# First version of a graph-convolution, residual and layer-norm kernel in raw Bass: degree histogram and lookup, dense row pass, and sorted-edge gather, segment-sum and scatter pipeline

A Trainium2 kernel in raw Bass, reviewed for correctness before it was run.

## The reference

~~~python
import numpy as np
import jax
import jax.numpy as jnp
def _softmax(x, axis=-1):
    return jax.nn.softmax(x, axis=axis)
def _gelu(x):
    return jax.nn.gelu(x, approximate=True)
def _silu(x):
    return jax.nn.silu(x)
def _sigmoid(x):
    return jax.nn.sigmoid(x)
def _layernorm(x, axis=-1, eps=1e-05):
    m = jnp.mean(x, axis=axis, keepdims=True)
    v = jnp.var(x, axis=axis, keepdims=True)
    return (x - m) / jnp.sqrt(v + eps)
def _scatter_add(tgt, idx, src, axis=0):
    return tgt.at[idx].add(src)
def _segment_sum(src, seg, n):
    return jax.ops.segment_sum(src, seg, n)
kernel_name = 'mk_gnn_resnorm_d1_gnn_r64_321fbf'
def setup_inputs(seed: int=0):
    np.random.seed(seed)
    _w = jnp.asarray
    def _rec_inputs():
        import jax
        import jax.numpy as jnp
        _gk = jax.random.key(seed)
        x = -0.000202 + 1 * jax.random.normal(jax.random.fold_in(_gk, 1), (100000, 256), jnp.float32)
        src = jax.random.randint(jax.random.fold_in(_gk, 2), (25000,), 0, 100000, jnp.int32)
        dst = jnp.minimum((100000 * jax.random.uniform(jax.random.fold_in(_gk, 3), (25000,)) ** 2.0).astype(jnp.int32), 99999)
        _o = jnp.argsort(dst, stable=True)
        src = src[_o]
        dst = dst[_o]
        return (x, src, dst)
    x, src, dst = _rec_inputs()
    def _L0_gnn_setup():
        import jax, jax.numpy as jnp
        import numpy as np
        N_NODES = 25000
        N_EDGES = 6250
        D = 256
        key = jax.random.key(seed)
        k1, k2, k3, k4, k5 = jax.random.split(key, 5)
        feat = jax.random.normal(k1, (N_NODES, D), dtype=jnp.float32)
        src = jax.random.randint(k2, (N_EDGES,), 0, N_NODES, dtype=jnp.int32)
        dst = jax.random.randint(k3, (N_EDGES,), 0, N_NODES, dtype=jnp.int32)
        a = float(np.sqrt(6.0 / (D + D)))
        W1 = jax.random.uniform(k4, (D, D), minval=-a, maxval=a, dtype=jnp.float32)
        W2 = jax.random.uniform(k5, (D, D), minval=-a, maxval=a, dtype=jnp.float32)
        b = jnp.zeros((D,), dtype=jnp.float32)
        return {'feat': feat, 'W1': W1, 'W2': W2, 'b': b, 'src': src, 'dst': dst}
    _L0_gnn_all = _L0_gnn_setup()
    _L0_gnn_in = {k: v for k, v in _L0_gnn_all.items() if k in ('W1', 'W2', 'b')}
    del _L0_gnn_all
    return {'x': x, 'src': src, 'dst': dst, 'L0_gnn_W1': _L0_gnn_in['W1'], 'L0_gnn_W2': _L0_gnn_in['W2'], 'L0_gnn_b': _L0_gnn_in['b']}
def reference(x, src, dst, L0_gnn_W1, L0_gnn_W2, L0_gnn_b):
    import jax
    import jax.numpy as jnp
    def _L0_gnn_ref(feat, W1, W2, b, src, dst):
        import jax, jax.numpy as jnp
        import numpy as np
        N_NODES = 25000
        N_EDGES = 6250
        D = 256
        n = feat.shape[0]
        ones = jnp.ones(src.shape[0], dtype=feat.dtype)
        out_deg = jnp.maximum(jax.ops.segment_sum(ones, src, num_segments=n), 1.0)
        in_cnt = jax.ops.segment_sum(ones, dst, num_segments=n)
        t1 = feat @ W1
        msg = t1[src] + feat[src] * feat[dst] @ W2
        scale = jnp.sqrt(out_deg[src]) * jnp.sqrt(out_deg[dst])
        msg = msg / scale[:, None]
        agg = jax.ops.segment_sum(msg, dst, num_segments=n)
        embed = jnp.where(in_cnt[:, None] > 0, t1 + agg, jnp.zeros_like(t1))
        embed = embed + b
        embed = jax.nn.leaky_relu(embed, negative_slope=0.01)
        norm = jnp.linalg.norm(embed, axis=1, keepdims=True)
        embed = embed / jnp.maximum(norm, 1e-12)
        return embed
    x = _layernorm(x + _L0_gnn_ref(x, L0_gnn_W1, L0_gnn_W2, L0_gnn_b, src, dst), axis=-1)
    return x
_drawn_inputs = setup_inputs
def setup_inputs(seed=0):
    import zlib
    import numpy as np
    out = dict(_drawn_inputs(seed))
    spreads = {'L0_gnn_b': (0.0, 0.1)}
    factors = {}
    for name, (base, spread) in spreads.items():
        noise = np.random.default_rng([zlib.crc32(name.encode()), seed]).standard_normal(out[name].shape)
        drawn = base * np.exp(spread * noise) if base else spread * noise
        out[name] = jnp.asarray(drawn.astype(out[name].dtype))
    for name, factor in factors.items():
        out[name] = (out[name] * factor).astype(out[name].dtype)
    return out
~~~

## The kernel

A first version; none has passed the check yet.

The kernel first writes LayerNorm(x + c) for every row, where c is the normalised leaky bias that a node with no incoming edge receives. It then recomputes the rows that have incoming edges and overwrites them. Out-degrees come from one-hot fp16 matmuls into a PSUM histogram, and their square roots go to a DRAM table that is looked up per edge. Edges are sorted by destination, so each tile of 128 edges is summed with a match matrix plus a carry from the tile before, pushed through W1 and W2, normalised, and scattered only by the last edge of each destination. All five engines run hand-synchronised software pipelines.

~~~python
def gnn_resnorm(nc, x, src, dst, w1, w2, b, out):
    from contextlib import ExitStack
    import concourse.bass as bass
    from concourse import mybir
    F32, F16, I32 = mybir.dt.float32, mybir.dt.float16, mybir.dt.int32
    ALU = mybir.AluOpType
    ACT = mybir.ActivationFunctionType
    P = 128
    N, D = x.shape
    E = src.shape[0]
    KB = D // P
    TILES = -(-E // P)
    TOP = P
    REST = TILES - TOP
    E_LAST = E - (TILES - 1) * P
    HI = -(-N // P)
    HH = HI // 2
    TABLE = P * HI
    PAD_SRC = TABLE - 1
    PAD_DST = 150000
    SKIP = 1 << 18
    LN_EPS = 1e-5
    SLOPE = 0.01
    R = 8
    ROWS = P * R
    CHUNKS = N // ROWS
    LEFT = N - CHUNKS * ROWS
    RL = 7
    PL = LEFT // RL
    STEPS = CHUNKS + 1
    NX = 6
    D0 = 2
    DPASSES = (CHUNKS - D0) // NX
    D1 = D0 + DPASSES * NX
    LK = TILES // STEPS
    assert HI == 2 * HH and PL * RL == LEFT and LK * STEPS == TILES
    ER = 8
    EPASSES = TILES // ER - 1
    E0 = 4
    E1 = E0 + ER * EPASSES
    G0 = ER
    G1 = G0 + ER * EPASSES
    AHEAD = 4
    SCATTER_LAG = 8
    x_chunks = x[0:CHUNKS * ROWS, :].rearrange("(c p r) d -> c p (r d)", p=P, r=R)
    o_chunks = out[0:CHUNKS * ROWS, :].rearrange("(c p r) d -> c p (r d)", p=P, r=R)
    x_left = x[CHUNKS * ROWS:N, :].rearrange("(p r) d -> p (r d)", r=RL)
    o_left = out[CHUNKS * ROWS:N, :].rearrange("(p r) d -> p (r d)", r=RL)
    table = nc.dram_tensor("degree_root_table", (TABLE, 1), F32).ap()
    keys = nc.dram_tensor("edge_keys", (1 + TILES * P,), F32).ap()
    ctx = ExitStack()
    with ctx:
        def sb(name, shape, dt=F32):
            return ctx.enter_context(nc.sbuf_tensor(name, shape, dt))
        def pb(name, shape, dt=F32):
            return ctx.enter_context(nc.psum_tensor(name, shape, dt))
        def sem(name):
            return ctx.enter_context(nc.semaphore(name))
        def sems(name, n):
            return [sem(f"{name}{k}") for k in range(n)]
        ident = sb("ident", [P, P])
        iota_i = sb("iota_i", [P, HI], I32)
        iota_h = sb("iota_h", [P, HI], F16)
        w_sb = sb("w_sb", [P, 2, KB, D])
        brow = sb("brow", [1, D])
        ones = sb("ones", [1, P])
        eps = sb("eps", [P, 1])
        minus1 = sb("minus1", [1, 1])
        cst = sb("cst", [P, 1, D])
        bb = sb("bb", [P, D])
        cjunk = sb("cjunk", [P, D])
        cn = sb("cn", [P, 4])
        rows_i = sb("rows_i", [P, 3, 2, P], I32)
        rows_f = sb("rows_f", [P, 3, 2, P])
        cols = sb("cols", [P, 3, TILES])
        cols_i = sb("cols_i", [P, 2, TILES], I32)
        hilo_i = sb("hilo_i", [P, 2, 2, TILES], I32)
        hilo = sb("hilo", [P, 2, 2, TILES])
        tix_f = sb("tix_f", [P, TILES, 2])
        tix = sb("tix", [P, TILES, 2], I32)
        same = sb("same", [P, TILES])
        rix_f = sb("rix_f", [P, TILES, 2])
        rix = sb("rix", [P, TILES, 2], I32)
        weight = sb("weight", [P, TILES])
        oh_lo = sb("oh_lo", [P, 2, P], F16)
        oh_hi = sb("oh_hi", [P, 2, HI], F16)
        root = sb("root", [P, HI])
        xy = sb("xy", [P, NX, R, D])
        bst = sb("bst", [P, 2, R, 6])
        mv = sb("mv", [P, NX, R, 2])
        std = sb("std", [P, NX, R])
        rstd = sb("rstd", [P, NX, R])
        nmr = sb("nmr", [P, NX, R])
        lk_ix = sb("lk_ix", [P, 2, LK, 2], I32)
        lk_v = sb("lk_v", [P, 2, LK, 2])
        lk_p = sb("lk_p", [P, LK])
        xs = sb("xs", [P, ER, D])
        xd = sb("xd", [P, ER, D])
        gix = sb("gix", [P, ER, 2], I32)
        six = sb("six", [P, 4, 1], I32)
        kr = sb("kr", [P, 4, 1 + P])
        match = sb("match", [P, 2, P])
        goes_on = sb("goes_on", [P, 2, P])
        tsum = sb("tsum", [P, 2, KB, P])
        ab = sb("ab", [P, 2, 2, KB, P])
        z = sb("z", [P, 4, D])
        lr = sb("lr", [P, 4, D])
        sq = sb("sq", [P, 2, D])
        ss = sb("ss", [P, 4, 2])
        nr = sb("nr", [P, 4, 2])
        y = sb("y", [P, 4, D])
        est = sb("est", [P, 4, 6])
        emv = sb("emv", [P, 4, 2])
        esd = sb("esd", [P, 4, 2])
        eo = sb("eo", [P, 4, D])
        hist = [pb(f"hist{k}", [P, 512]) for k in range(2)]
        ps_t = [pb(f"ps_t{k}", [P, 512]) for k in range(2)]
        ps_x = [pb(f"ps_x{k}", [P, 512]) for k in range(2)]
        ps_e = [pb(f"ps_e{k}", [P, 512]) for k in range(2)]
        s_zero = sem("s_zero")
        s_ident = sem("s_ident")
        s_iota = sem("s_iota")
        s_go = sem("s_go")
        s_rows = sem("s_rows")
        s_bias = sem("s_bias")
        s_w = sem("s_w")
        s_setup = sem("s_setup")
        s_rows_f = sem("s_rows_f")
        s_keys = sem("s_keys")
        s_cols = sem("s_cols")
        s_cols_read = sem("s_cols_read")
        s_csq = sem("s_csq")
        s_cready = sem("s_cready")
        s_onehot = sem("s_onehot")
        s_hist = sem("s_hist")
        s_clip = sem("s_clip")
        s_root = sem("s_root")
        s_table = sem("s_table")
        s_load = sems("s_load", NX)
        s_store = sems("s_store", NX)
        s_added = sem("s_added")
        s_bst = sem("s_bst")
        s_var = sem("s_var")
        s_std = sem("s_std")
        s_recip = sem("s_recip")
        s_rstd = sem("s_rstd")
        s_normed = sem("s_normed")
        s_lkix = sem("s_lkix")
        s_lk = sems("s_lk", 2)
        s_lkp = sem("s_lkp")
        s_weight = sem("s_weight")
        s_gix = sem("s_gix")
        s_rowsin = sems("s_rowsin", ER)
        s_kr = sems("s_kr", 4)
        s_match = sem("s_match")
        s_tt = sem("s_tt")
        s_xt = sem("s_xt")
        s_tsum = sem("s_tsum")
        s_ab = sem("s_ab")
        s_emb = sem("s_emb")
        s_z = sem("s_z")
        s_leaky = sem("s_leaky")
        s_sq = sem("s_sq")
        s_norm = sem("s_norm")
        s_clamp = sem("s_clamp")
        s_unit = sem("s_unit")
        s_y = sem("s_y")
        s_est = sem("s_est")
        s_evar = sem("s_evar")
        s_esd = sem("s_esd")
        s_ers = sem("s_ers")
        s_eo = sem("s_eo")
        s_scat = sems("s_scat", 4)
        block = ctx.enter_context(nc.Block())
        def lap(n, k, i, off):
            return (n // k) * i + off // k
        def parts(c):
            return (PL, RL) if isinstance(c, int) and c == CHUNKS else (P, R)
        @block.sync
        def _(sp):
            def load(i, off):
                c, slot = NX * i + off, off % NX
                pc, rc = parts(c)
                if off >= NX or not isinstance(i, int):
                    sp.wait_ge(s_store[slot], 16 * lap(NX, NX, i, off))
                sp.dma_start(xy[0:pc, slot, 0:rc, :].rearrange("p r d -> p (r d)"),
                             x_left if pc == PL else x_chunks[c]).then_inc(s_load[slot], 16)
            def store(i, off):
                c, slot = NX * i + off, off % NX
                pc, rc = parts(c)
                sp.wait_ge(s_normed, c + 1)
                sp.dma_start(o_left if pc == PL else o_chunks[c],
                             xy[0:pc, slot, 0:rc, :].rearrange("p r d -> p (r d)")).then_inc(s_store[slot], 16)
            def load_keys(i, off):
                t = ER * i + off
                if off >= 4 or not isinstance(i, int):
                    sp.wait_ge(s_match, t - 3)
                sp.dma_start(kr[:, off % 4, :],
                             keys[bass.ds(t * P, 1 + P)].rearrange("(o e) -> o e", o=1).to_broadcast([P, 1 + P])
                             ).then_inc(s_kr[off % 4], 16)
            sp.wait_ge(s_zero, 1)
            for k, (vec, first) in enumerate(((src, 0), (dst, 0), (dst, 1))):
                full = (TILES - 1) * P
                sp.dma_start(rows_i[:, k, 0, :], vec[first:first + TOP * P].rearrange("(t e) -> t e", e=P)).then_inc(s_rows, 16)
                sp.dma_start(rows_i[0:REST - 1, k, 1, :],
                             vec[first + TOP * P:first + full].rearrange("(t e) -> t e", e=P)).then_inc(s_rows, 16)
                sp.dma_start(rows_i[REST - 1:REST, k, 1, 0:E_LAST - first],
                             vec[first + full:E].rearrange("(o e) -> o e", o=1)).then_inc(s_rows, 16)
            sp.dma_start(bb[:, :], b.rearrange("(o d) -> o d", o=1).to_broadcast([P, D])).then_inc(s_bias, 16)
            for c in range(3):
                load(0, c)
            sp.dma_start(brow[:, :], b.rearrange("(o d) -> o d", o=1)).then_inc(s_w, 16)
            sp.dma_start(w_sb[:, 0, :, :], w1.rearrange("(k p) n -> p k n", p=P)).then_inc(s_w, 16)
            sp.dma_start(w_sb[:, 1, :, :], w2.rearrange("(k p) n -> p k n", p=P)).then_inc(s_w, 16)
            sp.wait_ge(s_rows_f, 1)
            sp.dma_start(keys[0:1].rearrange("(o e) -> o e", o=1), minus1[:, :]).then_inc(s_keys, 16)
            sp.dma_start(keys[1:1 + TOP * P].rearrange("(t e) -> t e", e=P), rows_f[:, 1, 0, :]).then_inc(s_keys, 16)
            sp.dma_start(keys[1 + TOP * P:1 + TILES * P].rearrange("(t e) -> t e", e=P),
                         rows_f[0:REST, 1, 1, :]).then_inc(s_keys, 16)
            sp.wait_ge(s_root, 1)
            sp.dma_start(table.rearrange("(l h) o -> l (h o)", h=HI), root[:, :]).then_inc(s_table, 16)
            for c in range(D0):
                load(0, c + 3)
                if c >= 1:
                    store(0, c - 1)
            with sp.Fori(0, DPASSES) as i:
                for u in range(NX):
                    load(i, D0 + u + 3)
                    store(i, D0 + u - 1)
            for c in range(D1, STEPS + 1):
                if c + 3 < STEPS:
                    load(0, c + 3)
                store(0, c - 1)
            sp.wait_ge(s_keys, 48)
            for t in range(E0):
                load_keys(0, t)
            with sp.Fori(0, EPASSES) as i:
                for u in range(ER):
                    load_keys(i, E0 + u)
            for t in range(E1, TILES):
                load_keys(0, t)
        @block.gpsimd
        def _(pool):
            nc.gpsimd.memset(rows_i[:, 0, :, :], PAD_SRC)
            nc.gpsimd.memset(rows_i[:, 1, :, :], PAD_DST)
            nc.gpsimd.memset(rows_i[:, 2, :, :], PAD_DST + 1)
            nc.gpsimd.memset(minus1[:, :], -1.0)
            nc.gpsimd.memset(ones[:, :], 1.0)
            nc.gpsimd.memset(eps[:, :], LN_EPS)
            nc.gpsimd.memset(ident[:, :], 0.0).then_inc(s_zero, 1)
            pool.wait_ge(s_zero, 1)
            nc.gpsimd.affine_select(out=ident[:, :], in_=ident[:, :], compare_op=ALU.not_equal, fill=1.0,
                                    base=0, pattern=[[-1, P]], channel_multiplier=1).then_inc(s_ident, 1)
            nc.gpsimd.iota(iota_i[:, :], pattern=[[1, HI]], base=0, channel_multiplier=0).then_inc(s_iota, 1)
            nc.gpsimd.memset(lk_v[:, :, :, :], 1.0)
            nc.gpsimd.memset(xs[:, :, :], 0.0)
            nc.gpsimd.memset(xd[:, :, :], 0.0).then_inc(s_zero, 1)
            def look_up(i, off):
                c, slot = NX * i + off, off % 2
                pool.wait_ge(s_lkix, c + 1)
                pool.sem_inc(s_go)
                for j in range(LK):
                    for k in range(2):
                        nc.gpsimd.indirect_dma_start(
                            lk_v[:, slot, j, k:k + 1], None, table,
                            bass.IndirectOffsetOnAxis(ap=lk_ix[:, slot, j, k:k + 1], axis=0),
                            bounds_check=last_entry, oob_is_err=False).then_inc(s_lk[slot], 16)
            last_entry = pool.to_reg(TABLE - 1)
            last_row = pool.to_reg(N - 1)
            pool.wait_ge(s_zero, 2)
            pool.wait_ge(s_table, 16)
            for c in range(D0):
                look_up(0, c)
            with pool.Fori(0, DPASSES) as i:
                for u in range(NX):
                    look_up(i, D0 + u)
            for c in range(D1, STEPS):
                look_up(0, c)
            def gather(i, off):
                t, slot = ER * i + off, off % ER
                pool.wait_ge(s_gix, t + 1)
                if off >= ER or not isinstance(i, int):
                    pool.wait_ge(s_y, t - ER + 1)
                    pool.wait_ge(s_tt, t - ER + 1)
                pool.sem_inc(s_go)
                for k, buf in enumerate((xs, xd)):
                    nc.gpsimd.indirect_dma_start(
                        buf[:, slot, :], None, x,
                        bass.IndirectOffsetOnAxis(ap=gix[:, slot, k:k + 1], axis=0),
                        bounds_check=last_row, oob_is_err=False).then_inc(s_rowsin[slot], 16)
            def scatter(i, off):
                t, slot = ER * i + off, off % 4
                pool.wait_ge(s_eo, t + 1)
                pool.sem_inc(s_go)
                nc.gpsimd.indirect_dma_start(
                    out, bass.IndirectOffsetOnAxis(ap=six[:, slot, 0:1], axis=0), eo[:, slot, :], None,
                    bounds_check=last_row, oob_is_err=False).then_inc(s_scat[slot], 16)
            for t in range(SCATTER_LAG):
                gather(0, t)
            for slot in range(NX):
                pool.wait_ge(s_store[slot], 16 * (-(-(STEPS - slot) // NX)))
            for t in range(SCATTER_LAG, G0):
                gather(0, t)
                scatter(0, t - SCATTER_LAG)
            with pool.Fori(0, EPASSES) as i:
                for u in range(ER):
                    gather(i, G0 + u)
                    scatter(i, G0 + u - SCATTER_LAG)
            for t in range(G1, TILES + SCATTER_LAG):
                if t < TILES:
                    gather(0, t)
                scatter(0, t - SCATTER_LAG)
            for slot in range(4):
                pool.wait_ge(s_scat[slot], 16 * (TILES // 4))
        @block.scalar
        def _(act):
            act.wait_ge(s_setup, 1)
            nc.scalar.activation(cjunk[:, :], cst[:, 0, :], ACT.Square, accum_out=cn[:, 0:1]).then_inc(s_csq, 1)
            act.wait_ge(s_csq, 1)
            nc.scalar.activation(cn[:, 1:2], cn[:, 0:1], ACT.Sqrt).then_inc(s_csq, 1)
            act.wait_ge(s_clip, 1)
            nc.scalar.activation(root[:, :], root[:, :], ACT.Sqrt).then_inc(s_root, 1)
            def dense_std(i, off):
                c, slot = NX * i + off, off % NX
                pc, rc = parts(c)
                act.wait_ge(s_var, c + 1)
                nc.scalar.activation(std[0:pc, slot, 0:rc], mv[0:pc, slot, 0:rc, 1], ACT.Sqrt,
                                     bias=eps[0:pc, :]).then_inc(s_std, 1)
            def dense_norm(i, off):
                c, slot = NX * i + off, off % NX
                pc, rc = parts(c)
                act.wait_ge(s_rstd, c + 1)
                for r in range(rc):
                    last = nc.scalar.activation(xy[0:pc, slot, r, :], xy[0:pc, slot, r, :], ACT.Identity,
                                                scale=rstd[0:pc, slot, r:r + 1], bias=nmr[0:pc, slot, r:r + 1])
                last.then_inc(s_normed, 1)
            dense_std(0, 0)
            for c in range(1, D0):
                dense_std(0, c)
                dense_norm(0, c - 1)
            with act.Fori(0, DPASSES) as i:
                for u in range(NX):
                    dense_std(i, D0 + u)
                    dense_norm(i, D0 + u - 1)
            for c in range(D1, STEPS):
                dense_std(0, c)
                dense_norm(0, c - 1)
            dense_norm(0, STEPS - 1)
            def take_product(i, off):
                t, slot = ER * i + off, off % 4
                act.wait_ge(s_emb, t + 1)
                if off >= 4 or not isinstance(i, int):
                    act.wait_ge(s_leaky, t - 3)
                nc.scalar.activation(z[:, slot, :], ps_e[off % 2][:, 0:D], ACT.Identity).then_inc(s_z, 1)
            def row_norm(i, off):
                t, slot = ER * i + off, off % 4
                act.wait_ge(s_leaky, t + 1)
                nc.scalar.activation(sq[:, off % 2, :], lr[:, slot, :], ACT.Square,
                                     accum_out=ss[:, slot, 0:1]).then_inc(s_sq, 1)
                act.wait_ge(s_sq, t + 1)
                nc.scalar.activation(ss[:, slot, 1:2], ss[:, slot, 0:1], ACT.Sqrt).then_inc(s_norm, 1)
            def edge_std(i, off):
                t, slot = ER * i + off, off % 4
                act.wait_ge(s_evar, t + 1)
                nc.scalar.activation(esd[:, slot, 0:1], emv[:, slot, 1:2], ACT.Sqrt,
                                     bias=eps[:, :]).then_inc(s_esd, 1)
            def edge_step(i, off, t):
                if t is None or t < TILES:
                    take_product(i, off)
                if t is None or 1 <= t < TILES + 1:
                    row_norm(i, off - 1)
                if t is None or t >= 2:
                    edge_std(i, off - 2)
            for t in range(E0):
                edge_step(0, t, t)
            with act.Fori(0, EPASSES) as i:
                for u in range(ER):
                    edge_step(i, E0 + u, None)
            for t in range(E1, TILES + 2):
                edge_step(0, t, t)
        @block.vector
        def _(dve):
            done = [0]
            def setup(ins):
                done[0] += 1
                ins.then_inc(s_setup, 1)
                dve.wait_ge(s_setup, done[0])
            dve.wait_ge(s_bias, 16)
            setup(nc.vector.scalar_tensor_tensor(out=cst[:, 0, :], in0=bb[:, :], scalar=SLOPE, in1=bb[:, :],
                                                 op0=ALU.mult, op1=ALU.max))
            dve.wait_ge(s_rows, 144)
            nc.vector.tensor_copy(rows_f[:, :, :, :], rows_i[:, :, :, :]).then_inc(s_rows_f, 1)
            dve.wait_ge(s_iota, 1)
            setup(nc.vector.tensor_copy(iota_h[:, :], iota_i[:, :]))
            dve.wait_ge(s_cols, 6)
            setup(nc.vector.tensor_copy(cols[:, 0:2, :].rearrange("p k t -> p (k t)"), ps_t[0][:, 0:2 * TILES]))
            setup(nc.vector.tensor_copy(cols[:, 2, :], ps_t[1][:, 0:TILES]))
            setup(nc.vector.tensor_copy(cols_i[:, :, :], cols[:, 0:2, :]))
            setup(nc.vector.tensor_scalar(hilo_i[:, 0, :, :], cols_i[:, :, :], P - 1, None, ALU.bitwise_and))
            setup(nc.vector.tensor_scalar(hilo_i[:, 1, :, :], cols_i[:, :, :], 7, None, ALU.logical_shift_right))
            setup(nc.vector.tensor_copy(hilo[:, :, :, :], hilo_i[:, :, :, :]))
            def one_hots(i, off):
                t, slot = 2 * i + off, off % 2
                if off >= 2 or not isinstance(i, int):
                    dve.wait_ge(s_hist, t - 1)
                nc.vector.tensor_scalar(oh_lo[:, slot, :], iota_h[:, 0:P], hilo[:, 0, 0, bass.ds(t, 1)], None,
                                        ALU.is_equal)
                nc.vector.tensor_scalar(oh_hi[:, slot, :], iota_h[:, :], hilo[:, 1, 0, bass.ds(t, 1)], None,
                                        ALU.is_equal).then_inc(s_onehot, 1)
            for t in range(2):
                one_hots(0, t)
            with dve.Fori(0, (TILES - 4) // 2) as i:
                for u in range(2):
                    one_hots(i, 2 + u)
            for t in range(TILES - 2, TILES):
                one_hots(0, t)
            for k in range(2):
                setup(nc.vector.scalar_tensor_tensor(out=tix_f[:, :, k], in0=hilo[:, 0, k, :], scalar=float(HI),
                                                     in1=hilo[:, 1, k, :], op0=ALU.mult, op1=ALU.add))
            setup(nc.vector.tensor_copy(tix[:, :, :], tix_f[:, :, :]))
            setup(nc.vector.tensor_tensor(same[:, :], cols[:, 1, :], cols[:, 2, :], ALU.is_equal))
            setup(nc.vector.tensor_copy(rix_f[:, :, 0], cols[:, 0, :]))
            setup(nc.vector.scalar_tensor_tensor(out=rix_f[:, :, 1], in0=same[:, :], scalar=float(SKIP),
                                                 in1=cols[:, 1, :], op0=ALU.mult, op1=ALU.add))
            setup(nc.vector.tensor_copy(rix[:, :, :], rix_f[:, :, :]))
            dve.wait_ge(s_csq, 2)
            setup(nc.vector.tensor_scalar(cn[:, 2:3], cn[:, 1:2], 1e-12, None, ALU.max))
            setup(nc.vector.reciprocal(cn[:, 3:4], cn[:, 2:3]))
            setup(nc.vector.tensor_scalar(cst[:, 0, :], cst[:, 0, :], cn[:, 3:4], None, ALU.mult))
            dve.wait_ge(s_hist, TILES)
            nc.vector.tensor_scalar(root[:, 0:HH], hist[0][:, 0:HH], 1.0, None, ALU.max)
            nc.vector.tensor_scalar(root[:, HH:HI], hist[1][:, 0:HH], 1.0, None, ALU.max).then_inc(s_clip, 1)
            def edge_weight(i, off):
                c, slot = NX * i + off, off % 2
                dve.wait_ge(s_lk[slot], 32 * LK * (lap(NX, 2, i, off) + 1))
                nc.vector.tensor_tensor(lk_p[:, :], lk_v[:, slot, :, 0], lk_v[:, slot, :, 1], ALU.mult).then_inc(s_lkp, 1)
                dve.wait_ge(s_lkp, c + 1)
                nc.vector.reciprocal(weight[:, bass.ds(c * LK, LK)], lk_p[:, :]).then_inc(s_weight, 1)
            def look_up_indices(i, off):
                c, slot = NX * i + off, off % 2
                nc.vector.tensor_copy(lk_ix[:, slot, :, :], tix[:, bass.ds(c * LK, LK), :]).then_inc(s_lkix, 1)
            def dense_stats(i, off):
                c, slot = NX * i + off, off % NX
                pc, rc = parts(c)
                dve.wait_ge(s_load[slot], 16 * (lap(NX, NX, i, off) + 1))
                nc.vector.tensor_tensor(xy[0:pc, slot, 0:rc, :], xy[0:pc, slot, 0:rc, :],
                                        cst[0:pc, :, :].to_broadcast([pc, rc, D]), ALU.add).then_inc(s_added, 1)
                dve.wait_ge(s_added, c + 1)
                for r in range(rc):
                    last = nc.vector.bn_stats(bst[0:pc, off % 2, r, :], xy[0:pc, slot, r, :])
                last.then_inc(s_bst, 1)
                dve.wait_ge(s_bst, c + 1)
                look_up_indices(i, off)
                for r in range(rc):
                    last = nc.vector.bn_aggr(mv[0:pc, slot, r, :], bst[0:pc, off % 2, r, :])
                last.then_inc(s_var, 1)
            def dense_rstd(i, off):
                c, slot = NX * i + off, off % NX
                pc, rc = parts(c)
                dve.wait_ge(s_std, c + 1)
                nc.vector.reciprocal(rstd[0:pc, slot, 0:rc], std[0:pc, slot, 0:rc]).then_inc(s_recip, 1)
                dve.wait_ge(s_recip, c + 1)
                nc.vector.scalar_tensor_tensor(out=nmr[0:pc, slot, 0:rc], in0=mv[0:pc, slot, 0:rc, 0], scalar=-1.0,
                                               in1=rstd[0:pc, slot, 0:rc], op0=ALU.mult, op1=ALU.mult).then_inc(s_rstd, 1)
            for c in range(D0):
                dense_stats(0, c)
                if c >= 1:
                    dense_rstd(0, c - 1)
            with dve.Fori(0, DPASSES) as i:
                for u in range(NX):
                    edge_weight(i, D0 + u - 2)
                    dense_stats(i, D0 + u)
                    dense_rstd(i, D0 + u - 1)
            for c in range(D1, STEPS + 2):
                edge_weight(0, c - 2)
                if c < STEPS:
                    dense_stats(0, c)
                if c <= STEPS:
                    dense_rstd(0, c - 1)
            def row_indices(i, off):
                t, slot = ER * i + off, off % ER
                nc.vector.tensor_copy(gix[:, slot, :], rix[:, bass.ds(t, 1), :].rearrange("p o k -> p (o k)")).then_inc(s_gix, 1)
            def match_keys(i, off):
                t, slot = ER * i + off, off % 2
                dve.wait_ge(s_kr[off % 4], 16 * (lap(ER, 4, i, off) + 1))
                if off >= 2 or not isinstance(i, int):
                    dve.wait_ge(s_tt, t - 1)
                nc.vector.tensor_scalar(match[:, slot, :], kr[:, off % 4, 1:1 + P], cols[:, 1, bass.ds(t, 1)],
                                        weight[:, bass.ds(t, 1)], ALU.is_equal, ALU.mult)
                nc.vector.tensor_scalar(goes_on[:, slot, :], kr[:, off % 4, 1:1 + P], kr[:, off % 4, 0:1], None,
                                        ALU.is_equal).then_inc(s_match, 1)
            def combine(i, off):
                t, slot = ER * i + off, off % 2
                dve.wait_ge(s_match, t + 1)
                dve.wait_ge(s_tt, t + 1)
                if off >= 1 or not isinstance(i, int):
                    dve.wait_ge(s_tsum, t)
                for k in range(KB):
                    last = nc.vector.scalar_tensor_tensor(
                        out=tsum[:, slot, k, :], in0=goes_on[:, slot, :], scalar=tsum[:, 1 - slot, k, P - 1:P],
                        in1=ps_t[slot][:, k * P:(k + 1) * P], op0=ALU.mult, op1=ALU.add)
                last.then_inc(s_tsum, 1)
                dve.wait_ge(s_tsum, t + 1)
                dve.wait_ge(s_xt, t + 1)
                if off >= 2 or not isinstance(i, int):
                    dve.wait_ge(s_emb, t - 1)
                xt = ps_x[slot][:, 0:D].rearrange("p (k e) -> p k e", k=KB)
                nc.vector.tensor_tensor(ab[:, slot, 0, :, :], tsum[:, slot, :, :], xt, ALU.add)
                nc.vector.tensor_tensor(ab[:, slot, 1, :, :], tsum[:, slot, :, :], xt, ALU.mult).then_inc(s_ab, 1)
            def leaky(i, off):
                t, slot = ER * i + off, off % 4
                dve.wait_ge(s_z, t + 1)
                nc.vector.scalar_tensor_tensor(out=lr[:, slot, :], in0=z[:, slot, :], scalar=SLOPE,
                                               in1=z[:, slot, :], op0=ALU.mult, op1=ALU.max).then_inc(s_leaky, 1)
            def residual(i, off, then_indices):
                t, slot = ER * i + off, off % 4
                dve.wait_ge(s_norm, t + 1)
                nc.vector.tensor_scalar(nr[:, slot, 0:1], ss[:, slot, 1:2], 1e-12, None, ALU.max).then_inc(s_clamp, 1)
                dve.wait_ge(s_clamp, t + 1)
                nc.vector.reciprocal(nr[:, slot, 1:2], nr[:, slot, 0:1]).then_inc(s_unit, 1)
                dve.wait_ge(s_unit, t + 1)
                nc.vector.scalar_tensor_tensor(out=y[:, slot, :], in0=lr[:, slot, :], scalar=nr[:, slot, 1:2],
                                               in1=xd[:, off % ER, :], op0=ALU.mult, op1=ALU.add).then_inc(s_y, 1)
                dve.wait_ge(s_y, t + 1)
                nc.vector.bn_stats(est[:, slot, :], y[:, slot, :]).then_inc(s_est, 1)
                dve.wait_ge(s_est, t + 1)
                if then_indices:
                    row_indices(i, off + 3 + AHEAD)
                nc.vector.bn_aggr(emv[:, slot, :], est[:, slot, :]).then_inc(s_evar, 1)
            def finish(i, off):
                t, slot = ER * i + off, off % 4
                dve.wait_ge(s_esd, t + 1)
                nc.vector.reciprocal(esd[:, slot, 1:2], esd[:, slot, 0:1]).then_inc(s_ers, 1)
                dve.wait_ge(s_ers, t + 1)
                if off >= 4 or not isinstance(i, int):
                    dve.wait_ge(s_scat[slot], 16 * lap(ER, 4, i, off))
                nc.vector.tensor_copy(six[:, slot, :], rix[:, bass.ds(t, 1), 1:2].rearrange("p o k -> p (o k)"))
                nc.vector.tensor_scalar(eo[:, slot, :], y[:, slot, :], emv[:, slot, 0:1], esd[:, slot, 1:2],
                                        ALU.subtract, ALU.mult).then_inc(s_eo, 1)
            nc.vector.memset(tsum[:, 1, :, :], 0.0).then_inc(s_setup, 1)
            dve.wait_ge(s_setup, done[0] + 1)
            dve.wait_ge(s_weight, STEPS)
            for t in range(AHEAD):
                row_indices(0, t)
            match_keys(0, 0)
            def edge_step(i, off, t):
                more = t is None or t + AHEAD < TILES
                if t is not None and t < 3:
                    row_indices(i, off + AHEAD)
                if t is None or t + 1 < TILES:
                    match_keys(i, off + 1)
                if t is None or t < TILES:
                    combine(i, off)
                if t is None or 2 <= t < TILES + 2:
                    leaky(i, off - 2)
                if t is None or 3 <= t < TILES + 3:
                    residual(i, off - 3, more)
                if t is None or t >= 4:
                    finish(i, off - 4)
            for t in range(E0):
                edge_step(0, t, t)
            with dve.Fori(0, EPASSES) as i:
                for u in range(ER):
                    edge_step(i, E0 + u, None)
            for t in range(E1, TILES + 4):
                edge_step(0, t, t)
        @block.tensor
        def _(pe):
            pe.wait_ge(s_rows_f, 1)
            pe.wait_ge(s_ident, 1)
            for k in range(3):
                bank, at = (ps_t[0], k * TILES) if k < 2 else (ps_t[1], 0)
                nc.tensor.transpose(bank[:, at:at + TOP], rows_f[:, k, 0, :], ident[:, :]).then_inc(s_cols, 1)
                nc.tensor.transpose(bank[:, at + TOP:at + TILES], rows_f[0:REST, k, 1, :],
                                    ident[0:REST, 0:REST]).then_inc(s_cols, 1)
            def count_sources(i, off, first=False, last=False):
                t, slot = 2 * i + off, off % 2
                pe.wait_ge(s_onehot, t + 1)
                for k in range(2):
                    ins = nc.tensor.matmul(hist[k][:, 0:HH], oh_lo[:, slot, :], oh_hi[:, slot, k * HH:(k + 1) * HH],
                                           start=first, stop=last)
                ins.then_inc(s_hist, 1)
            for t in range(2):
                count_sources(0, t, first=(t == 0))
            with pe.Fori(0, (TILES - 4) // 2) as i:
                for u in range(2):
                    count_sources(i, 2 + u)
            for t in range(TILES - 2, TILES):
                count_sources(0, t, last=(t == TILES - 1))
            def sum_edges(i, off):
                t, slot = ER * i + off, off % 2
                pe.wait_ge(s_rowsin[off % ER], 32 * (lap(ER, ER, i, off) + 1))
                pe.wait_ge(s_match, t + 1)
                if off >= 2 or not isinstance(i, int):
                    pe.wait_ge(s_tsum, t - 1)
                for k in range(KB):
                    last = nc.tensor.matmul(ps_t[slot][:, k * P:(k + 1) * P], xs[:, off % ER, k * P:(k + 1) * P],
                                            match[:, slot, :], start=True, stop=True)
                last.then_inc(s_tt, 1)
                if off >= 2 or not isinstance(i, int):
                    pe.wait_ge(s_ab, t - 1)
                for k in range(KB):
                    last = nc.tensor.transpose(ps_x[slot][:, k * P:(k + 1) * P], xd[:, off % ER, k * P:(k + 1) * P],
                                               ident[:, :])
                last.then_inc(s_xt, 1)
            def embed(i, off):
                t, slot = ER * i + off, off % 2
                pe.wait_ge(s_ab, t + 1)
                if off >= 2 or not isinstance(i, int):
                    pe.wait_ge(s_z, t - 1)
                for m in range(2):
                    for k in range(KB):
                        nc.tensor.matmul(ps_e[slot][:, 0:D], ab[:, slot, m, k, :], w_sb[:, m, k, :],
                                         start=(m == 0 and k == 0), stop=False)
                nc.tensor.matmul(ps_e[slot][:, 0:D], ones[:, :], brow[:, :], start=False, stop=True).then_inc(s_emb, 1)
            pe.wait_ge(s_w, 48)
            pe.wait_ge(s_zero, 2)
            for t in range(E0):
                sum_edges(0, t)
                if t >= 1:
                    embed(0, t - 1)
            with pe.Fori(0, EPASSES) as i:
                for u in range(ER):
                    sum_edges(i, E0 + u)
                    embed(i, E0 + u - 1)
            for t in range(E1, TILES + 1):
                if t < TILES:
                    sum_edges(0, t)
                embed(0, t - 1)
_INS = ['x', 'src', 'dst', 'L0_gnn_W1', 'L0_gnn_W2', 'L0_gnn_b']
_OUTS = [((100000, 256), 'float32')]
def kernel(**inputs):
    import numpy as _np
    import concourse.bacc as _bacc
    from concourse import mybir as _mybir
    from concourse.bass_utils import run_bass_kernel_spmd as _run
    nc = _bacc.Bacc("TRN2", target_bir_lowering=False, num_devices=1)
    arrays, args = {}, []
    for name in _INS:
        a = _np.ascontiguousarray(inputs[name])
        arrays[f"in_{name}_dram"] = a
        args.append(nc.dram_tensor(f"in_{name}_dram", a.shape, _mybir.dt.from_np(a.dtype), kind="ExternalInput").ap())
    for i, (shape, dtype) in enumerate(_OUTS):
        dt = _mybir.dt.from_np(_np.dtype(dtype))
        args.append(nc.dram_tensor(f"out_{i}_dram", shape, dt, kind="ExternalOutput").ap())
    gnn_resnorm(nc, *args)
    r = _run(nc, [arrays], core_ids=[0])
    got = tuple(r.results[0][f"out_{i}_dram"] for i in range(len(_OUTS)))
    return got[0]
~~~

## The check

The check is the build for the chip, then a run in the instruction-level simulator with its race detector on. The run must end, and the outputs must be finite and agree with the reference within bounds. The ways it can end:

A. it passes
B. a data race: two accesses to the same memory (SBUF, PSUM or DRAM) that nothing orders, a PSUM bank conflict among them
C. a semaphore race: a wait that different increments can meet, or an increment or clear that is not ordered with a wait and can change what the wait sees
D. deadlock or hang: instructions wait on each other for ever, whether the build finds the cycle, the simulator stops, or the run times out
E. NaN or inf turns up in an output or on the way
F. wrong values: finite, but they differ from the reference by more than the check allows
G. a read of memory that was never written or still holds another tile's data, or an access out of bounds
H. the build refuses the kernel: no space, an operand or instruction that the hardware rules do not allow, or a check of the builder such as low-precision accumulation
I. the chip stops the program with an error

## The review, before the run

**Constants.** TILES=196, E_LAST=40, HI=782, HH=391, CHUNKS=97, LEFT=672=96·7, STEPS=98, LK=2, DPASSES=15, D1=92, EPASSES=23, E1=188, G1=192. The assert holds. SBUF use is about 140 KB per partition. The eight `[P, 512]` fp32 PSUM tensors fill exactly eight banks.

**Setup.**
- Pads are memset before `s_zero` reaches 1, and SP waits for that. All nine row DMAs are covered by `s_rows` 144.
- Six transposes meet `s_cols` 6. Columns 0:392 fit one bank.
- One-hot slots wait `s_hist >= t-1`. Only t=0 has `start`, and each histogram half owns its bank, so no other group clears its written-bits, which the Trainium skill's PSUM page says happens per bank and quadrant.
- PAD_SRC maps to entry 100095 and PAD_DST to 88755. Both are inside TABLE=100096.
- `eps` reaches ScalarE through `s_zero`, the bias DMA, `s_bias` and `s_setup`.

**Dense pass.**
- Load c waits `16*(c//6)` on its slot, which is the store of c-6, issued two steps earlier.
- Stats, std, rstd, norm and store are chained by `s_var`, `s_std`, `s_rstd` and `s_normed`. Loop and tail cover 0..97 once each.
- Reuse of `rstd` and `nmr` is ordered through the store and the next load.
- Lookups add 64 per chunk. `edge_weight(c-2)` waits `32*LK*(c//2)` before `lk_ix` is rewritten, so lookups of two chunks never share a semaphore in flight.

**Edge pass, reuse.**
- `xs`/`xd`: gather t waits `s_y` and `s_tt` at t-7. `s_y` also implies the `s_xt` wait in `combine(t-8)`.
- `gix`: rewritten at step t-4, after `combine(t-8)` proved the old gather landed.
- `kr`: load t waits `s_match >= t-3`.
- `match`, `ps_t`, `ps_x`, `ab`, `ps_e`: depth two, guarded by `s_tt`, `s_tsum`, `s_ab`, `s_emb` and `s_z` at t-1. No bank is written and read at once.
- `z`, `lr`, `ss`, `emv`, `esd`: depth four, ordered through `s_leaky`, `s_norm` and `s_esd`.
- `six`/`eo`: wait `16*(t//4)` on `s_scat`. The final wait is 16·49.
- Same-engine read-after-write on VectorE and ScalarE has an explicit wait in each case (`s_added`, `s_bst`, `s_tsum`, `s_clamp`, `s_ers` and `s_sq` among them).

**Deadlock.** At VectorE step s, `finish(s-4)` needs scatter s-8. The Pool queue issues it after gather s, whose indices come from step s-4. `leaky(s-2)` needs `embed(s-2)`, which precedes `sum_edges(s)` on the PE. ScalarE step s-2 needs only VectorE step s-1 or earlier. The first eight gathers need indices only up to step 3, before any scatter wait. No cycle was found.

**Values.** Integers stay below 2^24 (at most 362143). Only the last edge of a destination keeps an in-range row, since `same` adds SKIP. Skipped `xd` rows hold zeros or old finite rows and are never scattered. The carry through `goes_on` handles a destination that spans tiles. `(tsum+xt)@W1 + (tsum*xt)@W2 + b` matches the reference. Stale `xs` rows on pads meet zero match entries for real columns. Every sqrt and reciprocal is guarded.

**DRAM.** `keys` reads follow `s_keys` 48, and `table` reads follow `s_table`. Scatters into `out` start only after Pool has waited 17 or 16 stores on every `s_store` slot.

**Least trust.** Up to four scatters may be in flight into `out`. DMAs of one queue are not ordered by the queue (the skill's DMA page). Their rows are disjoint, so only a detector that takes the whole of `out` per scatter would object. Next come two builder questions: register-held scalar operands such as `weight[:, bass.ds(t, 1)]`, and the merge of two size-one dims in `rix[:, bass.ds(t, 1), 1:2].rearrange("p o k -> p (o k)")`, whose strides are 2 and 1.

Chances: A 0.63, B 0.10, C 0.03, D 0.05, E 0.02, F 0.05, G 0.03, H 0.08, I 0.01.

Forecast: A

## The result

The version passed the check.

## Why

The version passed. No earlier try and no run with a part left out is shown, so the reasons below come from reading the code. None of the slips named was run.

**Dense stores against scatters into `out`.** A scatter overwrites rows that the dense pass also stores. Before the first scatter, Pool runs `pool.wait_ge(s_store[slot], 16 * (-(-(STEPS - slot) // NX)))`. With 98 chunks over six slots this asks for 17 stores on slots 0 and 1, and 16 on the others. Plain floor division of `STEPS - slot` would leave chunks 93 to 97 out of the wait.

**Lookup slots.** Each chunk issues four lookups on one semaphore, which makes 64. `dve.wait_ge(s_lk[slot], 32 * LK * (lap(NX, 2, i, off) + 1))` asks for all of them. `edge_weight` for chunk c-2 stands before `dense_stats` for chunk c, which rewrites `lk_ix` in the same slot. In the other order, indices could change under a lookup in flight.

**Gather buffers.** Gather t waits for `t - ER + 1` on both `s_y` and `s_tt`, so tile t-8 has been matched and added. The transpose of its `xd` rows is covered too, because `combine` waits on `s_xt` before `residual` can raise `s_y`. The `s_tt` wait by itself does not show that the transpose and `residual` are done with `xd`.

**Scatter buffers.** `finish` waits `16 * lap(ER, 4, i, off)` on its slot's own semaphore. That is 16 for each earlier scatter of that slot. A single semaphore for all four slots could be filled by other scatters.

**Pool order.** Pool issues gather t and then scatter t-8. That scatter needs `finish(t-8)`, which VectorE runs in step t-4. In the other direction, gather t stands behind scatter t-9, whose `finish` belongs to step t-5. With a lag of 3, Pool would stop at scatter t-3, which stands before gather t+1 in its code. VectorE would stop at `combine(t+1)`, which stands before `finish(t-3)` in step t+1. Each would wait for the other.

**PSUM groups.** `embed` sets `start=(m == 0 and k == 0)`, so four products and the bias form one sum. With `start=(k == 0)` the second weight matrix would begin again and lose the two products of the first. The two `start=True` matmuls into one `ps_t` bank are safe because each group is a single matmul, so no partial sum is left to lose. The histogram halves accumulate over the same trips, each in its own bank.

**Segment sums.** Every column of `tsum` holds the whole sum of its key within the tile. The carry from column `P - 1` of the other slot adds the part from earlier tiles. Only the last edge of a destination keeps an index in range. Since `xd` is gathered through the same index, it is valid exactly where a row is scattered. The first key in DRAM is -1 and `tsum[:, 1]` starts at zero, so tile 0 carries nothing in.

**Not settled.** Up to four scatters into `out` can be in flight, with disjoint rows. The pass shows that the detector did not object. It does not show whether the detector compares rows or leaves such scatters alone. `s_go` is incremented and never waited on, and what it is for cannot be read from the code. How close the outputs came to the bounds is not shown.

## On a chip

The Trainium skill's ScalarE page gives `Sqrt`, used here in the degree roots, the row norms and the standard deviations, a loose table budget and advises measuring. A simulator pass leaves open whether the chip skips out-of-range indices in the indirect DMAs as the simulator did; for that, nothing is shown.

## The review in hindsight

The forecast of A was right. What decided it was counting each reuse against its wait, for example "gather t waits `s_y` and `s_tt` at t-7. `s_y` also implies the `s_xt` wait", which closed `xs` and `xd`, with three readers between them. The count of "17 or 16 stores on every `s_store` slot" closed another large risk.

There is a real gap. The deadlock paragraph follows `finish` back to scatter s-8, but it does not follow gather s, which stands behind scatter s-9 on Pool. That edge closes in the same way, through VectorE step s-5.

The place named for least trust, several scatters in flight into `out`, could not be closed from the code. It was fair to leave a chance on B for it.

## What to carry to other kernels

In a software pipeline synchronised by hand, write down for each reused slot which tile its wait proves finished, and check that every reader of the old tile is covered, those on other engines included. Where one queue issues both gathers and scatters, follow the waits in both directions: from a gather back to the scatter in front of it, and from a scatter back to the gathers its data needs. For DMA semaphores, compare the wait with the full increments of all DMAs that share the slot, and keep one semaphore for each slot in flight.
